# A change to a kernel

A Trainium2 kernel in Tile. Each change is traced through the code before it is run; then its result is given, and at the end why.

## The inputs

From the reference program:

~~~python
kernel_name = 'mk_xattn_seq_d1_seqx_r2_f32fa6'
~~~

The reference program's inputs, by name, type and shape:

~~~text
x: float32 [2, 2048, 640]
ctx_768: float32 [2, 128, 384]
L0_xattn_Wq: float32 [640, 640]
L0_xattn_Wk: float32 [384, 640]
L0_xattn_Wv: float32 [384, 640]
L0_xattn_Wq_ca: float32 [4, 640]
L0_xattn_Wk_ca: float32 [384, 640]
L0_xattn_Wv_ca: float32 [384, 640]
L0_xattn_Wout: float32 [640, 640]
L0_xattn_b_out: float32 [640]
~~~

## The kernel

This version passes the check below. Parts that the changes do not touch are left out, as marked.

~~~python
from contextlib import ExitStack
import concourse.bass as bass
import concourse.tile as tile
from concourse import mybir
from concourse.masks import make_identity
from concourse._compat import with_exitstack
F32 = mybir.dt.float32
AF = mybir.ActivationFunctionType
ALU = mybir.AluOpType
AX = mybir.AxisListType
P = 128
HEADS = 8
T = 4
WITHIN = "within"
class TensorInOrder:
    def __init__(self, tc):
        self.tc, self.us = tc, 0.0
    def matmul(self, out, lhsT, rhs, **kw):
        ins = self.tc.nc.tensor.matmul(out, lhsT, rhs, **kw)
        self.tc.keep_in_program_order(ins)
        n = 1
        for size in rhs.shape[1:]:
            n *= size
        if min(lhsT.shape[0], lhsT.shape[1]) <= 32:
            self.us += (n / 1.2 + 97) / 2e3
        elif min(lhsT.shape[0], lhsT.shape[1]) <= 64:
            self.us += (n / 1.2 + 54) / 1e3
        else:
            self.us += 2 * max(n / 1.2, 109) / 1e3
    def transpose(self, out, in_, ident):
        ins = self.tc.nc.tensor.transpose(out, in_, ident)
        self.tc.keep_in_program_order(ins)
        self.us += 0.109
class Fill:
    def __init__(self, done, *parts):
        self.done, self.parts, self.open, self.us = done, list(parts), False, 0.0
    def add(self, *parts):
        self.parts += parts
    def blocked(self):
        return not self.parts or any(
            not w() if callable(w) else w not in self.done
            for w in getattr(self.parts[0], "needs", ())
        )
    def step(self, pe):
        if self.blocked():
            return False
        before = pe.us
        at = next(self.parts[0], self)
        self.us += pe.us - before
        self.open = at is WITHIN
        if at is self:
            self.parts.pop(0)
        return True
class Stage:
    def __init__(self, done, what, gen, *needs):
        self.done, self.what, self.gen, self.needs = done, what, gen, needs
    def __iter__(self):
        return self
    def __next__(self):
        self.needs = ()
        try:
            return next(self.gen)
        except StopIteration:
            self.done.add(self.what)
            raise
class Slots:
    def __init__(self, done, pool, number):
        self.done, self.pool = done, pool
        self.users = [set() for _ in range(number)]
    def free(self, n):
        return lambda: sum(u <= self.done for u in self.users) >= n
    def tile(self, shape, name, users):
        at = next(i for i, u in enumerate(self.users) if u <= self.done)
        self.users[at] = set(users)
        return self.pool.tile(shape, F32, tag=f"slot{at}", name=name)
class Mix:
    def __init__(self, pe, *fills):
        self.pe, self.fills, self.at = pe, [[f, w, f.us] for f, w in fills], None
    def step(self):
        if self.at is not None and self.at.open:
            return self.at.step(self.pe)
        for f, w, us in sorted(self.fills, key=lambda x: (x[0].us - x[2]) / x[1]):
            if f.step(self.pe):
                self.at = f
                return True
        return False
    def run(self, us=None):
        while us is None or us > 0:
            before = self.pe.us
            if not self.step():
                return 0.0
            if us is not None:
                us -= self.pe.us - before
        return us
    def until(self, done, what):
        while what not in done:
            for f, _, _ in self.fills:
                if any(getattr(p, "what", None) == what for p in f.parts):
                    while self.at is not None and self.at is not f and self.at.open:
                        self.at.step(self.pe)
                    self.at = f
                    if not f.step(self.pe):
                        assert what in done or self.step(), what
                    break
            else:
                assert what in done, what
@with_exitstack
def kernel_body(
# ... lines 109 to 114 left out
    Wv: bass.AP,
    Wq_ca: bass.AP,
    Wk_ca: bass.AP,
    Wv_ca: bass.AP,
    Wout: bass.AP,
    b_out: bass.AP,
    out: bass.AP,
):
    nc = tc.nc
    pe = TensorInOrder(tc)
    B, S, H = x.shape
    NTOK, CAD = enc.shape[1], enc.shape[2]
    NK = NTOK - T
    D = H // HEADS
    NCH = H // P
    NCC = CAD // P
    NST = S // P
    NSB = S // 512
    HALF = H // 2
    SCALE = float(D) ** -0.5
    NUM, DEN = CAD - 1, S - 1
    T1 = T - 1
    Y = HEADS * T1
    D2 = 2 * D
    R = D2 - P
    G = 32
    ONE = Y + T
    const = ctx.enter_context(tc.tile_pool(name="const", bufs=1))
    xrow = ctx.enter_context(tc.tile_pool(name="xrow", bufs=3))
    xqp = ctx.enter_context(tc.tile_pool(name="xqp", bufs=1))
    hbm = ctx.enter_context(tc.tile_pool(name="hbm", bufs=2, space=bass.MemoryType.DRAM))
    done = set()
    slots = Slots(done, xqp, NSB + 1)
    ps_m = ctx.enter_context(tc.tile_pool(name="ps_m", bufs=3, space=bass.MemoryType.PSUM))
    ps_a = ctx.enter_context(tc.tile_pool(name="ps_a", bufs=1, space=bass.MemoryType.PSUM))
    matmul = pe.matmul
    transpose = pe.transpose
    ps_turns = [ps_m]
    ps_turn = [0]
    def mm_tile(name, pool=None):
        if pool is None:
            pool = ps_turns[ps_turn[0] % len(ps_turns)]
            ps_turn[0] += 1
        return pool.tile([P, 512], F32, tag="mm", name=name)
    on = ["A"]
    turn = [0]
    def evacuate(dst, src):
        turn[0] += 1
        if on[0][turn[0] % len(on[0])] == "A":
            nc.scalar.copy(dst, src)
        else:
            nc.vector.tensor_copy(dst, src)
    ident = const.tile([P, P], F32, name="ident")
    make_identity(nc, ident)
    def band(t, pattern, width, base=0):
        nc.gpsimd.memset(t, 1.0)
        nc.gpsimd.affine_select(
            out=t, in_=t, compare_op=ALU.is_ge, fill=0.0,
            base=base, pattern=pattern, channel_multiplier=1,
        )
        nc.gpsimd.affine_select(
            out=t, in_=t, compare_op=ALU.is_ge, fill=0.0,
            base=width - 1 - base, pattern=[[-a, n] for a, n in pattern], channel_multiplier=-1,
        )
    side = const.tile([P, 2], F32, name="side")
    band(side, [[-D, 2]], D)
    quarter = const.tile([P, 4], F32, name="quarter")
    band(quarter, [[-R, 4]], R)
    halves = const.tile([P, 2], F32, name="halves")
    nc.gpsimd.tensor_tensor(halves, quarter[:, :2], quarter[:, 2:], ALU.add)
    ones4 = const.tile([P, 4], F32, name="ones4")
    band(ones4, [[-G, 4]], 1, -ONE)
    ones = const.tile([P, 1], F32, name="ones")
    nc.vector.tensor_reduce(ones, ones4, AX.X, ALU.add)
    VH = 2 * R
    VR = D - VH
    side2 = const.tile([P, 2], F32, name="side2")
    band(side2, [[-VH, 2]], VH)
    eighth = const.tile([P, HEADS], F32, name="eighth")
    band(eighth, [[-VR, HEADS]], VR)
    s2f = const.tile([P, NCC, HEADS, T], F32, name="s2f")
    nc.gpsimd.memset(s2f, 0.0)
    wq_sb = const.tile([P, NCH, H], F32, name="wq_sb")
    wq4 = const.tile([P, NCH, P], F32, name="wq4")
    wout_sb = const.tile([P, NCH, H], F32, name="wout_sb")
    bias_sb = const.tile([P, H], F32, name="bias_sb")
    wyz = const.tile([P, B, 4, 2, G], F32, name="wyz")
    wyz4 = const.tile([P, B, 4, G], F32, name="wyz4")
    nc.gpsimd.memset(wyz, 0.0)
    nc.gpsimd.memset(wyz4, 0.0)
    kpad = const.tile([P, B, 3 * 4, NK], F32, name="kpad")
    vpad = [const.tile([P, HEADS, VH + 2 * VR], F32, name=f"vpad_{b}") for b in range(B)]
    y_sb = const.tile([P, NST, HEADS, G], F32, name="y_sb")
    w2_sb = const.tile([B * HEADS * T, H], F32, name="w2_sb")
    p2pad = const.tile([P, NCC, B, HEADS, T], F32, name="p2pad")
    cap = ctx.enter_context(tc.tile_pool(name="cap", bufs=1))
    small = ctx.enter_context(tc.tile_pool(name="small", bufs=3))
    sp_stack = ExitStack()
    sp = sp_stack.enter_context(tc.tile_pool(name="setup", bufs=1))
    STEPS = P * NUM // DEN + 1
    steps = sp.tile([P, NST, STEPS], F32, name="steps")
    nc.gpsimd.memset(steps, 1.0)
    first = sp.tile([P, NST], F32, name="first")
    for st in range(NST):
        q0 = st * P * NUM // DEN
        nc.vector.memset(first[:, st : st + 1], float(q0))
        nc.gpsimd.affine_select(
            out=steps[:, st], in_=steps[:, st], compare_op=ALU.is_ge, fill=0.0,
            base=NUM * P * st - DEN * (q0 + 1), pattern=[[-DEN, STEPS]], channel_multiplier=NUM,
        )
    counted = sp.tile([P, NST], F32, name="counted")
    nc.vector.tensor_reduce(counted, steps, AX.X, ALU.add)
    nc.vector.tensor_tensor(counted, counted, first, ALU.add)
    query = const.tile([P, NST], mybir.dt.uint32, name="query")
    nc.vector.tensor_copy(query, counted)
    ctx_sb = sp.tile([NTOK, B, CAD], F32, name="ctx_sb")
    nc.sync.dma_start(ctx_sb, enc.rearrange("b t c -> t b c"))
    wqca_sb = sp.tile([T, H], F32, name="wqca_sb")
    nc.sync.dma_start(wqca_sb, Wq_ca)
    def by_chunk(t):
        g = t.rearrange("p (c d) -> p c d", c=4)
        return g[:, :, :P], g[:, :, P:]
    def load_x(b, st, name):
        t = xrow.tile([P, H], F32, tag="x", name=f"{name}_{b}_{st}")
        nc.sync.dma_start(t, x[b, st * P : (st + 1) * P, :])
        return t
    def block_rows(name):
        return xrow.tile([P, 4 * H], F32, tag="xz", name=name, bufs=1)
    ca0 = const.tile([P, 2, CAD], F32, name="ca0")
    def load_ca(b):
        nc.gpsimd.memset(ca0, 0.0)
        for g in range(4):
            for u in range(2):
                row = G * g + Y
                nc.gpsimd.dma_start(ca0[row : row + T, u, :], enc[b, NK:, :])
    load_ca(0)
    def load_grouped(dst, w):
        nc.sync.dma_start(dst[:, :4, :], w.rearrange("(c r) n -> r c n", c=4)[:P])
        for g in range(4):
            nc.sync.dma_start(dst[R * g : R * (g + 1), 4, :], w[D2 * g + P : D2 * (g + 1), :])
    w_c = {}
    def load_w(name, w):
        w_c[name] = sp.tile([P, NCC, H], F32, tag="w", name=f"w_{name}", bufs=3)
        nc.sync.dma_start(w_c[name], w.rearrange("(c p) n -> p c n", p=P))
    rows_of = block_rows("xz").rearrange("p (k n) -> p k n", k=4)
    for st in range(4):
        most, rest = by_chunk(x[0, st * P : (st + 1) * P, :])
        t = rows_of[:, st]
        nc.sync.dma_start(t[:, : 4 * P].rearrange("p (c d) -> p c d", c=4), most)
        nc.sync.dma_start(t[:, 4 * P :].rearrange("p (g d) -> p g d", g=4), rest)
        if st == 2:
            load_grouped(wq_sb, Wq)
    load_w("kca", Wk_ca)
    load_w("k", Wk)
    def columns(t, last):
        nc.vector.tensor_copy(
            last.rearrange("p n (g d) -> p n g d", g=4),
            t.rearrange("p n (g d) -> p n g d", g=4)[:, :, :, P:],
        )
        return lambda i, c: t[:, i, D2 * c : D2 * c + P] if c < 4 else last[:, i, :]
    ctxT = sp.tile([P, NCC, B, NTOK], F32, name="ctxT")
    caT = sp.tile([P, NCC, B * T], F32, name="caT")
    wqcaT = sp.tile([P, NCH, T], F32, name="wqcaT")
    def setup_first():
        for cc in range(NCC):
            pt = mm_tile(f"pt_ctx_{cc}")
            for b in range(B):
                transpose(
                    pt[:, b * NTOK : (b + 1) * NTOK], ctx_sb[:, b, cc * P : (cc + 1) * P], ident
                )
            evacuate(ctxT[:, cc, :, :].rearrange("p b t -> p (b t)"), pt[:, : B * NTOK])
        nc.vector.tensor_copy(
            caT.rearrange("p c (b t) -> p c b t", b=B), ctxT[:, :, :, NK:]
        )
        pw = mm_tile("pt_wqca")
        rest = sp.tile([T, P], F32, name="wqca_rest")
        nc.vector.tensor_copy(rest.rearrange("p (g d) -> p g d", g=4), by_chunk(wqca_sb)[1])
        for c in range(NCH):
            src = wqca_sb[:, D2 * c : D2 * c + P] if c < 4 else rest
            transpose(pw[:, c * T : (c + 1) * T], src, ident[:T, :T])
        nc.vector.tensor_copy(wqcaT.rearrange("p c t -> p (c t)"), pw[:, : NCH * T])
        spread_yz(wqcaT.rearrange("p (c x) t -> p c x t", x=1).to_broadcast([P, NCH, B, T]), Y)
    def spread_yz(w, k0):
        k1 = k0 + w.shape[3]
        for b in range(B):
            for j in range(2):
                nc.vector.tensor_scalar(
                    wyz[:, b, :, j, k0:k1], w[:, :4, b, :], side[:, j : j + 1], None, ALU.mult
                )
                nc.vector.tensor_scalar(
                    wyz4[:, b, 2 * j + 1, k0:k1], w[:, 4, b, :], halves[:, j : j + 1], None,
                    ALU.mult,
                )
    wq_of = columns(wq_sb, wq4)
    def setup_a2():
        mask = sp.tile([P, NCH, HEADS], F32, tag="mask", name="mask")
# ... lines 311 to 314 left out
        kca_of = columns(w_c["kca"], sp.tile([P, NCC, P], F32, tag="w4", name="kca4"))
        p2 = mm_tile("p2_kca")
# ... lines 317 to 327 left out
        flat = sp.tile([P, NCH, B, T], F32, name="flat_kca")
        nc.vector.tensor_copy(flat.rearrange("p c b t -> p (c b t)"), p2[:, : NCH * B * T])
        diff = sp.tile([P, NCH, B, T1], F32, name="diff_kca")
# ... lines 331 to 333 left out
        blk = sp.tile([P, NCH, B, HEADS, T1], F32, tag="blk", name="blk_kca")
# ... lines 335 to 342 left out
        for i in range(NCH):
            wqT = sp.tile([P, NCH, P], F32, tag="wqT", name=f"wqT_{i}", bufs=2)
# ... lines 345 to 366 left out
    def setup_keys():
        load_w("v", Wv)
        k_of = columns(w_c["k"], sp.tile([P, NCC, P], F32, tag="w4", name="k4"))
        for c in range(NCH):
# ... lines 371 to 380 left out
            for i in range(2 if c < 4 else 4):
                of = side[:, i : i + 1] if c < 4 else quarter[:, i : i + 1]
                nc.vector.tensor_scalar(kpad[:, :, 2 * c + i, :], pk3, of, None, ALU.mult)
            yield
    def setup_values():
        by_head = Wout.rearrange("(c j d) n -> j d c n", c=4, j=2)
        for j in range(2):
            nc.sync.dma_start(wout_sb[VH * j : VH * (j + 1), :4, :], by_head[j, :VH])
        for h in range(HEADS):
            nc.sync.dma_start(
                wout_sb[VR * h : VR * (h + 1), 4, :], Wout[D * h + VH : D * (h + 1), :]
            )
        nc.sync.dma_start(bias_sb, b_out[None, :].to_broadcast([P, H]))
        vca = sp.tile([B * T, NCH * P], F32, name="vca")
        def spread(dst, src, u):
            s4 = src.rearrange("p (h d) -> p h d", h=4)
            d4 = dst[:, 4 * u : 4 * u + 4, :]
            evacuate(d4[:, :, :VH], s4[:, :, :VH])
            for j in range(2):
                evacuate(
                    d4.rearrange("p (g j) d -> p g j d", j=2)[
                        :, :, j, VH + VR * j : VH + VR * (j + 1)
                    ],
                    s4.rearrange("p (g j) d -> p g j d", j=2)[:, :, j, VH:],
                )
        for u in range(2):
            pv = mm_tile(f"pvca_{u}")
            for cc in range(NCC):
                matmul(
                    pv[: B * T, :HALF],
                    caT[:, cc, :],
                    w_c["vca"][:, cc, u * HALF : (u + 1) * HALF],
                    start=(cc == 0),
                    stop=(cc == NCC - 1),
                )
            s4 = pv[: B * T, :HALF].rearrange("p (h d) -> p h d", h=4)
            evacuate(
                vca[:, : 4 * P].rearrange("p (h d) -> p h d", d=VH)[:, 4 * u : 4 * u + 4],
                s4[:, :, :VH],
            )
            evacuate(
# ... lines 422 to 425 left out
        pt = mm_tile("pt_vca")
# ... lines 427 to 431 left out
        vcaT = sp.tile([P, NCH, B, T], F32, name="vcaT")
        evacuate(vcaT.rearrange("p c b t -> p (c b t)"), pt[:, : NCH * B * T])
        mask = sp.tile([P, NCH, HEADS], F32, tag="mask", name="mask_v")
# ... lines 435 to 438 left out
        blk = sp.tile([P, NCH, B, HEADS, T], F32, tag="blk", name="blk_vca")
        for b in range(B):
            nc.vector.tensor_tensor(
                blk[:, :, b, :, :],
                vcaT[:, :, b, :].unsqueeze(2).to_broadcast([P, NCH, HEADS, T]),
                mask.unsqueeze(3).to_broadcast([P, NCH, HEADS, T]),
                ALU.mult,
            )
        yield
        for b in range(B):
            nc.gpsimd.memset(vpad[b], 0.0)
            for u in range(2):
                pv = mm_tile(f"pv_{b}_{u}")
                for cc in range(NCC):
                    matmul(
                        pv[:, :HALF],
                        ctxT[:, cc, b, :],
                        w_c["v"][:, cc, u * HALF : (u + 1) * HALF],
                        start=(cc == 0),
                        stop=(cc == NCC - 1),
                    )
                spread(vpad[b][:NK], pv[:NK, :HALF], u)
                yield
        for u in range(2):
            pw = mm_tile(f"pw2_{u}")
            for c in range(NCH):
                matmul(
                    pw[: B * HEADS * T, :HALF],
                    blk[:, c, :, :, :].rearrange("p b h t -> p (b h t)"),
                    wout_sb[:, c, u * HALF : (u + 1) * HALF],
                    start=(c == 0), stop=(c == NCH - 1),
                )
            evacuate(w2_sb[:, u * HALF : (u + 1) * HALF], pw[: B * HEADS * T, :HALF])
            yield
    late = ExitStack()
    pools = {}
    def open_late():
        for name, bufs in (("ea", 2), ("prod", 1), ("e", 2), ("ht", 5), ("eb", 1), ("pT", 1)):
            pools[name] = late.enter_context(tc.tile_pool(name=f"p_{name}", bufs=bufs))
    xt = {}
    blocks = [(b, sb) for b in range(B) for sb in range(NSB)]
    yz_of, o2_of, q_of, e_of, pT_of, early_of = {}, {}, {}, {}, {}, {}
    def x_tile(b, sb, again):
        users = [] if again else [("yz", b, sb)]
        users += [("q", b, sb)] if again or b == 0 else []
        t = slots.tile([P, 4, NCH, P], f"xt_{b}_{sb}", users)
        for kind in ("q",) if again else ("q", "yz") if b == 0 else ("yz",):
            xt[kind, b, sb] = t
        return t
    def x_first():
        t = x_tile(0, 0, False)
        flat = t.rearrange("p k c s -> p (k c s)")
        for n in range(4 * NCH):
            k, c = divmod(n, NCH)
            if n % 4 == 0:
                pt = mm_tile(f"pt_x_{n // 4}")
            transpose(
                pt[:, n % 4 * P : (n % 4 + 1) * P], rows_of[:, k, c * P : (c + 1) * P], ident
            )
            if n % 4 == 3:
                evacuate(flat[:, (n - 3) * P : (n + 1) * P], pt)
    def x_block(b, sb, again=False):
        t = x_tile(b, sb, again)
        xi = block_rows(f"xi_{b}_{sb}")
        most = xi[:, : 4 * 4 * P].rearrange("p (c r a) -> p c r a", c=4, a=R)
        rest = xi[:, 4 * 4 * P :].rearrange("p (r a) -> p r a", a=R)
        v = x[b, 512 * sb : 512 * (sb + 1), :].rearrange("(r s) (c d) -> s c r d", s=R, c=4)
        for i in range(4):
            rows = slice(R * i, R * (i + 1))
            nc.sync.dma_start(most[rows], v[:, :, :, R * i : R * (i + 1)])
            nc.sync.dma_start(rest[rows], v[:, i, :, P:])
        for k in range(4):
            nc.vector.transpose(
                t[:, k, :4], most[:, :, 4 * k : 4 * (k + 1)].rearrange("p c r a -> p c (r a)")
            )
        nc.vector.transpose(t[:, :, 4], rest.rearrange("p (k r) a -> p k (r a)", k=4))
        yield
    def yz_block(b, sb):
        t = xt["yz", b, sb]
        yz = yz_of[b, sb] = cap.tile([P, 2, 512], F32, tag="yz", name=f"yz_{b}_{sb}", bufs=NSB + 1)
# ... lines 519 to 543 left out
    def maxima(b, sq, mx, sb, gap):
        yz = yz_of[b, sb]
        for ct in range(NCC):
            for u in range(2):
                q4 = sq.tile([P, 4, 512], F32, tag="sq", name=f"s1_{b}_{sb}_{ct}_{u}")
# ... lines 549 to 560 left out
    def less_maxima(b, mx):
        mt = pools["ea"].tile([P, NCC, 2, P], F32, tag="ea", name=f"mt_{b}")
        nc.gpsimd.memset(mt, 0.0)
        mt_cols = mt.rearrange("p a j (g k) -> p (a j) g k", k=32)[:, :, :, ONE]
        nc.vector.tensor_reduce(mt_cols, mx.rearrange("p a j g s -> p (a j) g s"), AX.X, ALU.max)
        yield 1.0
        for j in range(2):
            pm = mm_tile(f"pm_{b}_{j}")
            for ct in range(NCC):
                transpose(pm[:, ct * P : (ct + 1) * P], mt[:, ct, j, :], ident)
            nc.vector.tensor_tensor(ca0[:, j, :], ca0[:, j, :], pm[:, :CAD], ALU.subtract)
        yield 1.0
    def contraction(b, sq, gap):
        prod = pools["prod"].tile([P, NCC, 2, 4, Y], F32, tag="prod", name=f"prod_{b}")
        for j in range(2):
            acc = mm_tile(f"acc_{b}_{j}", ps_a)
            def contract(st, e):
                for g in range(4):
                    matmul(
                        acc[32 * g : 32 * (g + 1), :CAD],
                        y_sb[:, st, 4 * j + g, :],
                        e[:, g, :],
                        start=(st == 0),
                        stop=(st == NST - 1),
                    )
            last = None
            for st in range(NST):
                q4 = sq.tile([P, 4, 512], F32, tag="sq", name=f"s2_{b}_{j}_{st}")
# ... lines 589 to 596 left out
                e = pools["ea"].tile([P, 4, CAD], F32, tag="ea", name=f"ea_{b}_{j}_{st}")
# ... lines 598 to 603 left out
            accs = pools["ea"].tile([P, 4, CAD], F32, tag="ea", name=f"accs_{b}_{j}")[:, 0, :]
# ... lines 605 to 607 left out
            for ct in range(NCC):
                transpose(pt[:, ct * P : (ct + 1) * P], accs[:, ct * P : (ct + 1) * P], ident)
            p4 = pt[:, :CAD].rearrange("p (a g k) -> p a g k", a=NCC, g=4)
            r = small.tile([P, NCC, 4], F32, tag="r1", name=f"r1_{b}_{j}")
            nc.vector.reciprocal(r, p4[:, :, :, ONE])
            nc.vector.tensor_tensor(
                prod[:, :, j, :, :], p4[:, :, :, :Y],
                r.unsqueeze(3).to_broadcast([P, NCC, 4, Y]), ALU.mult,
            )
            yield 0.0
        if b + 1 < B:
            load_ca(b + 1)
        for ct in range(NCC):
            nc.vector.tensor_reduce(
                s2f[:, ct, :, 1:],
                prod[:, ct, :, :, :].rearrange("p j g (h t) -> p h t (j g)", t=T1),
                AX.X, ALU.add,
            )
        N = NCC * HEADS
        s2 = s2f.rearrange("p a h t -> p (a h) t")
        m2 = small.tile([P, N], F32, tag="m2", name=f"m2_{b}", bufs=1)
        nc.vector.tensor_reduce(m2, s2, AX.X, ALU.max)
        p2 = small.tile([P, N, T], F32, tag="p2", name=f"p2_{b}", bufs=1)
        nc.vector.tensor_tensor(p2, s2, m2.unsqueeze(2).to_broadcast([P, N, T]), ALU.subtract)
        nc.scalar.activation(p2, p2, AF.Exp, scale=SCALE)
        r2 = small.tile([P, N], F32, tag="r2", name=f"r2_{b}", bufs=1)
        nc.vector.tensor_reduce(r2, p2, AX.X, ALU.add)
        nc.vector.reciprocal(r2, r2)
        nc.gpsimd.memset(p2pad, 0.0)
        nc.vector.tensor_tensor(
            p2pad[:, :, b], p2.rearrange("p (a h) t -> p a h t", a=NCC),
            r2.rearrange("p (a h) -> p a h", a=NCC).unsqueeze(3).to_broadcast([P, NCC, HEADS, T]),
            ALU.mult,
        )
        pt = mm_tile(f"pt_p2_{b}")
        yield 3.0
        for ct in range(NCC):
            transpose(
                pt[: B * HEADS * T, ct * P : (ct + 1) * P],
                p2pad[:, ct].rearrange("p b h t -> p (b h t)"), ident,
            )
        p2T = pools["ea"].tile([P, 4, CAD], F32, tag="ea", name=f"p2T_{b}")[: B * HEADS * T, 0, :]
        nc.scalar.copy(p2T, pt[: B * HEADS * T, :CAD])
        yield 1.5
        o2_of[b] = hbm.tile([CAD, H], F32, tag=f"o2_{b}", name=f"o2_{b}", bufs=1)
        for ct in range(NCC):
            o2 = xrow.tile([P, H], F32, tag="x", name=f"o2_{b}_{ct}")
            for u in range(2):
                cols = slice(u * HALF, (u + 1) * HALF)
                po = mm_tile(f"po2_{b}_{ct}_{u}")
                matmul(
                    po[:, :HALF], p2T[:, ct * P : (ct + 1) * P], w2_sb[:, cols],
                    start=True, stop=True,
                )
                nc.vector.tensor_tensor(o2[:, cols], po[:, :HALF], bias_sb[:, cols], ALU.add)
            nc.sync.dma_start(o2_of[b][ct * P : (ct + 1) * P, :], o2)
            yield 1.5
        done.add(("o2", b))
    def room(n):
        q_of[n] = slots.tile([P, NCH, 512], f"q_{n}", [("s", 2 * n), ("s", 2 * n + 1)])
        yield from ()
    def queries(n, chunks):
        t = xt["q", *blocks[n]]
        if n not in q_of:
            yield from room(n)
        for c in chunks:
            pq = mm_tile(f"pq_{n}_{c}")
            for i in range(NCH):
                matmul(
                    pq, wq_of(i, c), t[:, :, i, :],
                    start=(i == 0), stop=(i == NCH - 1),
                )
                if i < NCH - 1:
                    yield WITHIN
            evacuate(q_of[n][:, c, :], pq)
            yield
    def tiles(m):
        b, m = divmod(m, NST // 2)
        return [(b, 2 * m + k) for k in range(2)]
    def scores(m):
        q = q_of[m // 2]
        for b, st in tiles(m):
            rows = slice(st % 4 * P, (st % 4 + 1) * P)
            e = pools["e"].tile([P, HEADS, NTOK], F32, tag="e", name=f"p_{b}_{st}")
            for u in range(2):
                sc = mm_tile(f"sc_{b}_{st}_{u}")
                for i, c in enumerate((2 * u, 2 * u + 1, 4)):
                    to = sc[:, : 4 * NK].rearrange("p (i j k) -> p i j k", i=2, j=2)
                    n0 = 2 * c if c < 4 else 2 * (4 + u)
                    matmul(
                        to[:, i, :, :] if c < 4 else to[:, :, 1, :],
                        q[:, c, rows],
                        kpad[:, b, n0 : n0 + 2, :],
                        start=(i == 0),
                        stop=(i == 2),
                        skip_group_check=True,
                    )
                s4 = sc[:, : 4 * NK].rearrange("p (h k) -> p h k", k=NK)
                m = small.tile([P, 4], F32, tag="m", name=f"m_{b}_{st}_{u}")
                nc.vector.tensor_reduce(m, s4, AX.X, ALU.max)
                nc.vector.tensor_tensor(
                    e[:, 4 * u : 4 * u + 4, :NK], s4,
                    m.unsqueeze(2).to_broadcast([P, 4, NK]), ALU.subtract,
                )
                if u == 0:
                    yield
            et = e[:, :, :NK]
            nc.scalar.activation(et, et, AF.Exp, scale=SCALE)
            nc.gpsimd.memset(e[:, :, NK:], 0.0)
            r = small.tile([P, HEADS], F32, tag="r", name=f"r_{b}_{st}")
            nc.vector.tensor_reduce(r, et, AX.X, ALU.add)
            nc.vector.reciprocal(r, r)
            nc.gpsimd.tensor_tensor(et, et, r.unsqueeze(2).to_broadcast([P, HEADS, NK]), ALU.mult)
            e_of[b, st] = e
            yield
    def turned(m):
        eb = pools["eb"].tile([P, 4, 2, HEADS, R], F32, tag="eb", name=f"eb_{m}")
        for k, at in enumerate(tiles(m)):
            nc.vector.transpose(eb[:, :, k], e_of.pop(at).rearrange("p h (j b) -> p j h b", j=4))
        kept = hbm.tile([P, 4, 2 * HEADS * R], F32, tag="hbm", name=f"kept_{m}")
        nc.sync.dma_start(kept, eb.rearrange("p j k h a -> p j (k h a)"))
        pT = pT_of[m] = pools["pT"].tile([P, 4, 2, HEADS, R], F32, tag="pT", name=f"pT_{m}")
        by_keys = kept.rearrange("(i b) j n -> j b i n", i=4)
        for j in range(4):
            nc.sync.dma_start(
                pT[R * j : R * (j + 1)].rearrange("p i k h a -> p i (k h a)"), by_keys[j]
            )
        yield
    def values(m):
        N = 2 * P
        b = tiles(m)[0][0]
        xr = [load_x(b, tiles(m)[0][1], "xo")]
        pT = pT_of.pop(m)
        hsT = []
        for c0, n in ((0, 2), (2, 2), (4, 1)):
            ph = mm_tile(f"ph_{m}_{c0}")
            for k in range(n):
                for h in (2 * (c0 + k), 2 * (c0 + k) + 1) if c0 < 4 else ():
                    half = slice(VH * (h % 2), VH * (h % 2 + 1))
                    matmul(
                        ph[half, k * N : (k + 1) * N], vpad[b][:, h, :VH], pT[:, :, :, h, :].rearrange("p i k a -> p k i a"),
                        start=True, stop=True, skip_group_check=True,
                    )
            for h in (0, 2, 4, 6, 1, 3, 5, 7) if c0 == 4 else ():
                quarter = slice(R * (h // 2), R * (h // 2 + 1))
                matmul(
                    ph[quarter, :N], vpad[b][:, h, VH:], pT[:, :, :, h, :].rearrange("p i k a -> p k i a"),
                    start=(h % 2 == 0), stop=(h % 2 == 1), skip_group_check=True,
                )
            t = pools["ht"].tile([P, n * N], F32, tag=f"ht{n}", name=f"hsT_{m}_{c0}", bufs=2)
            evacuate(t, ph[:, : n * N])
            hsT += [t[:, k * N : (k + 1) * N] for k in range(n)]
            yield
        for k, (b, st) in enumerate(tiles(m)):
            rows = slice(k * P, (k + 1) * P)
            if k == 0:
                xr.append(load_x(b, st + 1, "xo"))
            whole = ("o2", b) in done
            if whole:
                add_second(xr[k], b, st)
            for u in range(2):
                cols = slice(u * HALF, (u + 1) * HALF)
                po = mm_tile(f"po_{b}_{st}_{u}")
                for c in range(NCH):
                    matmul(
                        po[:, :HALF], hsT[c][:, rows], wout_sb[:, c, cols],
                        start=(c == 0), stop=(c == NCH - 1),
                    )
                    if c == 2:
                        yield WITHIN
                nc.vector.tensor_tensor(xr[k][:, cols], xr[k][:, cols], po[:, :HALF], ALU.add)
                yield
            if ("o2", b) in done:
                if not whole:
                    add_second(xr[k], b, st)
                nc.sync.dma_start(out[b, st * P : (st + 1) * P, :], xr[k])
            else:
                early_of[b, st] = hbm.tile([P, H], F32, tag="early", name=f"early_{b}_{st}", bufs=8)
                nc.sync.dma_start(early_of[b, st], xr[k])
    def add_second(t, b, st):
        nc.gpsimd.indirect_dma_start(
            out=t, out_offset=None, in_=o2_of[b],
            in_offset=bass.IndirectOffsetOnAxis(ap=query[:, st : st + 1], axis=0),
            compute_op=ALU.add,
        )
    def completed(b, st):
        t = xrow.tile([P, H], F32, tag="x", name=f"xe_{b}_{st}")
        nc.sync.dma_start(t, early_of.pop((b, st)))
        add_second(t, b, st)
        nc.sync.dma_start(out[b, st * P : (st + 1) * P, :], t)
        yield
    def stage(what, gen, *needs):
        return Stage(done, what, gen, *needs)
    def pair(first, second):
        live = [first, second]
        while live:
            for g in list(live):
                at = WITHIN
                while at is WITHIN:
                    at = next(g, live)
                    if at is live:
                        live.remove(g)
                    else:
                        yield at
    def chain(*parts):
        for p in parts:
            yield from p
    def weave(main, fill):
        due = 0.0
        for gap in main:
            due = fill.run(due + gap)
    mx_of = {}
    sq_stack = ExitStack()
    sq = sq_stack.enter_context(tc.tile_pool(name="ps_sq", bufs=1, space=bass.MemoryType.PSUM))
    units = B * NST // 2
    def begin(b):
        mx_of[b] = small.tile([P, NCC, 2, 4, NSB], F32, tag="mx", name=f"mx_{b}", bufs=1)
    def ahead(m):
        parts, needs = [], []
        if m + 1 < units:
            parts.append(turned(m + 1))
        if m + 2 < units:
            parts.append(stage(("s", m + 2), scores(m + 2)))
        n = m // 2 + 2
        if NSB <= n < len(blocks):
            if m % 2 == 0:
                parts.insert(0, room(n))
                parts.append(queries(n, (0, 1, 2)))
                needs += [("again", *blocks[n]), slots.free(1)]
            else:
                parts.append(stage(("q", *blocks[n]), queries(n, (3, 4))))
        return stage(("t", m), pair(chain(*parts), values(m)), *needs)
    setup_first()
    begin(0)
    x_first()
    def adapter_stages(kind, b, sb, *needs):
        gen = x_block(b, sb) if kind == "x" else yz_block(b, sb)
        return stage((kind, b, sb), gen, *needs)
    def early(n):
        needs = [("x", *blocks[n])] if n else []
        return stage(("q", *blocks[n]), queries(n, range(NCH)), slots.free(1), *needs)
    own = Fill(
        done,
        adapter_stages("x", 0, 1),
        stage("keys", setup_keys()),
        adapter_stages("yz", 0, 1, ("half", 0, 0)),
        adapter_stages("x", 0, 2),
        stage("values", setup_values()),
        adapter_stages("yz", 0, 2, ("half", 0, 1)),
        adapter_stages("x", 0, 3),
        adapter_stages("yz", 0, 3, ("half", 0, 2)),
    )
    text = Fill(done, *[early(n) for n in range(NSB)])
    Mix(pe, (text, 1)).run(5.0)
    fill = Mix(pe, (own, 1), (text, 1))
    weave(setup_a2(), fill)
    own.parts.insert(0, adapter_stages("yz", 0, 0))
    for sb in range(NSB):
        fill.until(done, ("yz", 0, sb))
        weave(maxima(0, sq, mx_of[0], sb, 3.0), fill)
    fill.until(done, "values")
    sp_stack.close()
    open_late()
    text.add(
        stage(("s", 0), scores(0)), stage("turned", turned(0)), stage(("s", 1), scores(1)),
        *[ahead(m) for m in range(units)],
    )
    weave(less_maxima(0, mx_of[0]), fill)
    ps_turns[:] = [ps_m]
    on[0] = "D"
    own.add(adapter_stages("x", 1, 0, slots.free(1), ("q", *blocks[NSB - 1])))
    weave(contraction(0, sq, 2.0), fill)
    begin(1)
    on[0] = "A"
    ps_turns[:] = [ps_m, ps_m, ps_m, ps_a]
    own.add(adapter_stages("yz", 1, 0), *[stage("early", completed(*at)) for at in early_of])
    for sb in range(1, NSB):
        own.add(
            adapter_stages("x", 1, sb, slots.free(1)),
            adapter_stages("yz", 1, sb, ("half", 1, sb - 1)),
        )
    again = Fill(done, *[stage(("again", 1, sb), x_block(1, sb, True), slots.free(2)) for sb in range(NSB)])
    fill = Mix(pe, (own, 1), (text, 1), (again, 1))
    for sb in range(NSB):
        fill.until(done, ("yz", 1, sb))
        weave(maxima(1, sq, mx_of[1], sb, 4.8), fill)
    weave(less_maxima(1, mx_of[1]), fill)
    ps_turns[:] = [ps_m]
    on[0] = "AD"
    weave(contraction(1, sq, 2.0), fill)
    own.add(*[stage("early", completed(*at)) for at in early_of])
    sq_stack.close()
    ps_rest = ctx.enter_context(tc.tile_pool(name="ps_r", bufs=4, space=bass.MemoryType.PSUM))
# ... lines 901 to 904 left out
_INS = [
# ... lines 906 to 908 left out
_OUTS = [((2, 2048, 640), "float32")]
def kernel(**inputs):
# ... lines 911 to 917 left out
    for name in _INS:
        a = _np.ascontiguousarray(inputs[name])
        arrays[f"in_{name}_dram"] = a
        args.append(nc.dram_tensor(f"in_{name}_dram", a.shape, _mybir.dt.from_np(a.dtype), kind="ExternalInput").ap())
    for i, (shape, dtype) in enumerate(_OUTS):
        dt = _mybir.dt.from_np(_np.dtype(dtype))
        args.append(nc.dram_tensor(f"out_{i}_dram", shape, dt, kind="ExternalOutput").ap())
# ... lines 925 to 930 left out
~~~

## The check

Each version is built for the chip and then run in the instruction-level simulator with its race detector on. The run must end, and the outputs must be finite and agree with the reference within bounds. A version can fail by a data race, a semaphore race, a deadlock, NaN or inf, wrong values, a read of memory that it has not written, or a refusal by the build. The simulator fills memory that was never written with NaN and refuses most reads of bytes that still belong to an earlier tile. Tile gives a tile its slot at its first write; tiles of one tag take their slots in the order in which the code first writes them, while other ready work may be reordered; a deadlock over slots is found when the kernel is built. The race detector takes semaphore waits and drains, with what follows from them, as order. Queue order serves between TensorE's matmuls and transposes, except in the row-tile case below; on another engine it does not order a compute instruction's write after an earlier compute instruction's read, whatever the distance. It also counts as data races, when nothing orders them, two engines on one PSUM bank and 32-partition quadrant, reads included; two matmuls from different row tiles of one tiling mode into one bank and quadrant; and two Pool instructions in which different Q7 cores both read or both write the same 16 partitions, the cores being counted from each operand's start partition. A wait on an engine's compute instruction covers its earlier compute instructions. Most reads of SBUF or PSUM bytes last written under another tensor's name are refused, padding included.

## Change 1, to the kernel above

~~~diff
--- before.py
+++ after.py
@@ -140,13 +140,15 @@
     G = 32
     ONE = Y + T
     const = ctx.enter_context(tc.tile_pool(name="const", bufs=1))
-    xrow = ctx.enter_context(tc.tile_pool(name="xrow", bufs=3))
+    xrow = ctx.enter_context(tc.tile_pool(name="xrow", bufs=4))
     xqp = ctx.enter_context(tc.tile_pool(name="xqp", bufs=1))
     hbm = ctx.enter_context(tc.tile_pool(name="hbm", bufs=2, space=bass.MemoryType.DRAM))
     done = set()
     slots = Slots(done, xqp, NSB + 1)
     ps_m = ctx.enter_context(tc.tile_pool(name="ps_m", bufs=3, space=bass.MemoryType.PSUM))
     ps_a = ctx.enter_context(tc.tile_pool(name="ps_a", bufs=1, space=bass.MemoryType.PSUM))
+    def dma(out, in_):
+        tc.keep_in_program_order(nc.sync.dma_start(out, in_))
     matmul = pe.matmul
     transpose = pe.transpose
     ps_turns = [ps_m]
@@ -197,7 +199,6 @@
     wq_sb = const.tile([P, NCH, H], F32, name="wq_sb")
     wq4 = const.tile([P, NCH, P], F32, name="wq4")
     wout_sb = const.tile([P, NCH, H], F32, name="wout_sb")
-    bias_sb = const.tile([P, H], F32, name="bias_sb")
     wyz = const.tile([P, B, 4, 2, G], F32, name="wyz")
     wyz4 = const.tile([P, B, 4, G], F32, name="wyz4")
     nc.gpsimd.memset(wyz, 0.0)
@@ -205,8 +206,9 @@
     kpad = const.tile([P, B, 3 * 4, NK], F32, name="kpad")
     vpad = [const.tile([P, HEADS, VH + 2 * VR], F32, name=f"vpad_{b}") for b in range(B)]
     y_sb = const.tile([P, NST, HEADS, G], F32, name="y_sb")
-    w2_sb = const.tile([B * HEADS * T, H], F32, name="w2_sb")
-    p2pad = const.tile([P, NCC, B, HEADS, T], F32, name="p2pad")
+    N2 = B * HEADS * T
+    w2_sb = const.tile([N2 + 1, H], F32, name="w2_sb")
+    p2pad = const.tile([P, NCC, N2 + 1], F32, name="p2pad")
     cap = ctx.enter_context(tc.tile_pool(name="cap", bufs=1))
     small = ctx.enter_context(tc.tile_pool(name="small", bufs=3))
     sp_stack = ExitStack()
@@ -228,15 +230,15 @@
     query = const.tile([P, NST], mybir.dt.uint32, name="query")
     nc.vector.tensor_copy(query, counted)
     ctx_sb = sp.tile([NTOK, B, CAD], F32, name="ctx_sb")
-    nc.sync.dma_start(ctx_sb, enc.rearrange("b t c -> t b c"))
+    dma(ctx_sb, enc.rearrange("b t c -> t b c"))
     wqca_sb = sp.tile([T, H], F32, name="wqca_sb")
-    nc.sync.dma_start(wqca_sb, Wq_ca)
+    dma(wqca_sb, Wq_ca)
     def by_chunk(t):
         g = t.rearrange("p (c d) -> p c d", c=4)
         return g[:, :, :P], g[:, :, P:]
     def load_x(b, st, name):
         t = xrow.tile([P, H], F32, tag="x", name=f"{name}_{b}_{st}")
-        nc.sync.dma_start(t, x[b, st * P : (st + 1) * P, :])
+        dma(t, x[b, st * P : (st + 1) * P, :])
         return t
     def block_rows(name):
         return xrow.tile([P, 4 * H], F32, tag="xz", name=name, bufs=1)
@@ -249,19 +251,19 @@
                 nc.gpsimd.dma_start(ca0[row : row + T, u, :], enc[b, NK:, :])
     load_ca(0)
     def load_grouped(dst, w):
-        nc.sync.dma_start(dst[:, :4, :], w.rearrange("(c r) n -> r c n", c=4)[:P])
+        dma(dst[:, :4, :], w.rearrange("(c r) n -> r c n", c=4)[:P])
         for g in range(4):
-            nc.sync.dma_start(dst[R * g : R * (g + 1), 4, :], w[D2 * g + P : D2 * (g + 1), :])
+            dma(dst[R * g : R * (g + 1), 4, :], w[D2 * g + P : D2 * (g + 1), :])
     w_c = {}
     def load_w(name, w):
         w_c[name] = sp.tile([P, NCC, H], F32, tag="w", name=f"w_{name}", bufs=3)
-        nc.sync.dma_start(w_c[name], w.rearrange("(c p) n -> p c n", p=P))
+        dma(w_c[name], w.rearrange("(c p) n -> p c n", p=P))
     rows_of = block_rows("xz").rearrange("p (k n) -> p k n", k=4)
     for st in range(4):
         most, rest = by_chunk(x[0, st * P : (st + 1) * P, :])
         t = rows_of[:, st]
-        nc.sync.dma_start(t[:, : 4 * P].rearrange("p (c d) -> p c d", c=4), most)
-        nc.sync.dma_start(t[:, 4 * P :].rearrange("p (g d) -> p g d", g=4), rest)
+        dma(t[:, : 4 * P].rearrange("p (c d) -> p c d", c=4), most)
+        dma(t[:, 4 * P :].rearrange("p (g d) -> p g d", g=4), rest)
         if st == 2:
             load_grouped(wq_sb, Wq)
     load_w("kca", Wk_ca)
@@ -385,12 +387,12 @@
     def setup_values():
         by_head = Wout.rearrange("(c j d) n -> j d c n", c=4, j=2)
         for j in range(2):
-            nc.sync.dma_start(wout_sb[VH * j : VH * (j + 1), :4, :], by_head[j, :VH])
+            dma(wout_sb[VH * j : VH * (j + 1), :4, :], by_head[j, :VH])
         for h in range(HEADS):
-            nc.sync.dma_start(
+            dma(
                 wout_sb[VR * h : VR * (h + 1), 4, :], Wout[D * h + VH : D * (h + 1), :]
             )
-        nc.sync.dma_start(bias_sb, b_out[None, :].to_broadcast([P, H]))
+        dma(w2_sb[N2:, :], b_out[None, :])
         vca = sp.tile([B * T, NCH * P], F32, name="vca")
         def spread(dst, src, u):
             s4 = src.rearrange("p (h d) -> p h d", h=4)
@@ -463,12 +465,12 @@
             pw = mm_tile(f"pw2_{u}")
             for c in range(NCH):
                 matmul(
-                    pw[: B * HEADS * T, :HALF],
+                    pw[:N2, :HALF],
                     blk[:, c, :, :, :].rearrange("p b h t -> p (b h t)"),
                     wout_sb[:, c, u * HALF : (u + 1) * HALF],
                     start=(c == 0), stop=(c == NCH - 1),
                 )
-            evacuate(w2_sb[:, u * HALF : (u + 1) * HALF], pw[: B * HEADS * T, :HALF])
+            evacuate(w2_sb[:N2, u * HALF : (u + 1) * HALF], pw[:N2, :HALF])
             yield
     late = ExitStack()
     pools = {}
@@ -477,7 +479,8 @@
             pools[name] = late.enter_context(tc.tile_pool(name=f"p_{name}", bufs=bufs))
     xt = {}
     blocks = [(b, sb) for b in range(B) for sb in range(NSB)]
-    yz_of, o2_of, q_of, e_of, pT_of, early_of = {}, {}, {}, {}, {}, {}
+    yz_of, o2_of, q_of, e_of, pT_of, xr_of, early_of = {}, {}, {}, {}, {}, {}, {}
+    whole = set()
     def x_tile(b, sb, again):
         users = [] if again else [("yz", b, sb)]
         users += [("q", b, sb)] if again or b == 0 else []
@@ -505,8 +508,8 @@
         v = x[b, 512 * sb : 512 * (sb + 1), :].rearrange("(r s) (c d) -> s c r d", s=R, c=4)
         for i in range(4):
             rows = slice(R * i, R * (i + 1))
-            nc.sync.dma_start(most[rows], v[:, :, :, R * i : R * (i + 1)])
-            nc.sync.dma_start(rest[rows], v[:, i, :, P:])
+            dma(most[rows], v[:, :, :, R * i : R * (i + 1)])
+            dma(rest[rows], v[:, i, :, P:])
         for k in range(4):
             nc.vector.transpose(
                 t[:, k, :4], most[:, :, 4 * k : 4 * (k + 1)].rearrange("p c r a -> p c (r a)")
@@ -634,8 +637,10 @@
         nc.vector.tensor_reduce(r2, p2, AX.X, ALU.add)
         nc.vector.reciprocal(r2, r2)
         nc.gpsimd.memset(p2pad, 0.0)
+        nc.gpsimd.memset(p2pad[:, :, N2:], 1.0)
+        n2 = b * HEADS * T
         nc.vector.tensor_tensor(
-            p2pad[:, :, b], p2.rearrange("p (a h) t -> p a h t", a=NCC),
+            p2pad[:, :, n2 : n2 + HEADS * T].rearrange("p a (h t) -> p a h t", t=T), p2.rearrange("p (a h) t -> p a h t", a=NCC),
             r2.rearrange("p (a h) -> p a h", a=NCC).unsqueeze(3).to_broadcast([P, NCC, HEADS, T]),
             ALU.mult,
         )
@@ -643,15 +648,15 @@
         yield 3.0
         for ct in range(NCC):
             transpose(
-                pt[: B * HEADS * T, ct * P : (ct + 1) * P],
-                p2pad[:, ct].rearrange("p b h t -> p (b h t)"), ident,
-            )
-        p2T = pools["ea"].tile([P, 4, CAD], F32, tag="ea", name=f"p2T_{b}")[: B * HEADS * T, 0, :]
-        nc.scalar.copy(p2T, pt[: B * HEADS * T, :CAD])
+                pt[: N2 + 1, ct * P : (ct + 1) * P], p2pad[:, ct], ident,
+            )
+        p2T = pools["ea"].tile([P, 4, CAD], F32, tag="ea", name=f"p2T_{b}")[: N2 + 1, 0, :]
+        nc.scalar.copy(p2T, pt[: N2 + 1, :CAD])
         yield 1.5
         o2_of[b] = hbm.tile([CAD, H], F32, tag=f"o2_{b}", name=f"o2_{b}", bufs=1)
         for ct in range(NCC):
-            o2 = xrow.tile([P, H], F32, tag="x", name=f"o2_{b}_{ct}")
+            o2 = pools["ea"].tile([P, 4, CAD], F32, tag="ea", name=f"o2_{b}_{ct}")
+            o2 = o2.rearrange("p g k -> p (g k)")[:, :H]
             for u in range(2):
                 cols = slice(u * HALF, (u + 1) * HALF)
                 po = mm_tile(f"po2_{b}_{ct}_{u}")
@@ -659,8 +664,8 @@
                     po[:, :HALF], p2T[:, ct * P : (ct + 1) * P], w2_sb[:, cols],
                     start=True, stop=True,
                 )
-                nc.vector.tensor_tensor(o2[:, cols], po[:, :HALF], bias_sb[:, cols], ALU.add)
-            nc.sync.dma_start(o2_of[b][ct * P : (ct + 1) * P, :], o2)
+                evacuate(o2[:, cols], po[:, :HALF])
+            dma(o2_of[b][ct * P : (ct + 1) * P, :], o2)
             yield 1.5
         done.add(("o2", b))
     def room(n):
@@ -725,18 +730,27 @@
         for k, at in enumerate(tiles(m)):
             nc.vector.transpose(eb[:, :, k], e_of.pop(at).rearrange("p h (j b) -> p j h b", j=4))
         kept = hbm.tile([P, 4, 2 * HEADS * R], F32, tag="hbm", name=f"kept_{m}")
-        nc.sync.dma_start(kept, eb.rearrange("p j k h a -> p j (k h a)"))
+        dma(kept, eb.rearrange("p j k h a -> p j (k h a)"))
+        for _ in range(3):
+            yield
         pT = pT_of[m] = pools["pT"].tile([P, 4, 2, HEADS, R], F32, tag="pT", name=f"pT_{m}")
         by_keys = kept.rearrange("(i b) j n -> j b i n", i=4)
         for j in range(4):
-            nc.sync.dma_start(
-                pT[R * j : R * (j + 1)].rearrange("p i k h a -> p i (k h a)"), by_keys[j]
-            )
+            dma(pT[R * j : R * (j + 1)].rearrange("p i k h a -> p i (k h a)"), by_keys[j])
+        yield
+    def residual(m):
+        xr_of[m] = [load_x(b, st, "xo") for b, st in tiles(m)]
+        yield
+        yield
+        if ("o2", tiles(m)[0][0]) in done:
+            for t, at in zip(xr_of[m], tiles(m)):
+                add_second(t, *at)
+            whole.add(m)
         yield
     def values(m):
         N = 2 * P
         b = tiles(m)[0][0]
-        xr = [load_x(b, tiles(m)[0][1], "xo")]
+        xr = xr_of.pop(m)
         pT = pT_of.pop(m)
         hsT = []
         for c0, n in ((0, 2), (2, 2), (4, 1)):
@@ -760,11 +774,6 @@
             yield
         for k, (b, st) in enumerate(tiles(m)):
             rows = slice(k * P, (k + 1) * P)
-            if k == 0:
-                xr.append(load_x(b, st + 1, "xo"))
-            whole = ("o2", b) in done
-            if whole:
-                add_second(xr[k], b, st)
             for u in range(2):
                 cols = slice(u * HALF, (u + 1) * HALF)
                 po = mm_tile(f"po_{b}_{st}_{u}")
@@ -778,12 +787,12 @@
                 nc.vector.tensor_tensor(xr[k][:, cols], xr[k][:, cols], po[:, :HALF], ALU.add)
                 yield
             if ("o2", b) in done:
-                if not whole:
+                if m not in whole:
                     add_second(xr[k], b, st)
-                nc.sync.dma_start(out[b, st * P : (st + 1) * P, :], xr[k])
+                dma(out[b, st * P : (st + 1) * P, :], xr[k])
             else:
                 early_of[b, st] = hbm.tile([P, H], F32, tag="early", name=f"early_{b}_{st}", bufs=8)
-                nc.sync.dma_start(early_of[b, st], xr[k])
+                dma(early_of[b, st], xr[k])
     def add_second(t, b, st):
         nc.gpsimd.indirect_dma_start(
             out=t, out_offset=None, in_=o2_of[b],
@@ -792,14 +801,14 @@
         )
     def completed(b, st):
         t = xrow.tile([P, H], F32, tag="x", name=f"xe_{b}_{st}")
-        nc.sync.dma_start(t, early_of.pop((b, st)))
+        dma(t, early_of.pop((b, st)))
         add_second(t, b, st)
-        nc.sync.dma_start(out[b, st * P : (st + 1) * P, :], t)
+        dma(out[b, st * P : (st + 1) * P, :], t)
         yield
     def stage(what, gen, *needs):
         return Stage(done, what, gen, *needs)
-    def pair(first, second):
-        live = [first, second]
+    def together(*live):
+        live = list(live)
         while live:
             for g in list(live):
                 at = WITHIN
@@ -823,9 +832,9 @@
     def begin(b):
         mx_of[b] = small.tile([P, NCC, 2, 4, NSB], F32, tag="mx", name=f"mx_{b}", bufs=1)
     def ahead(m):
-        parts, needs = [], []
+        parts, needs, more = [], [], []
         if m + 1 < units:
-            parts.append(turned(m + 1))
+            more = [turned(m + 1), residual(m + 1)]
         if m + 2 < units:
             parts.append(stage(("s", m + 2), scores(m + 2)))
         n = m // 2 + 2
@@ -836,7 +845,7 @@
                 needs += [("again", *blocks[n]), slots.free(1)]
             else:
                 parts.append(stage(("q", *blocks[n]), queries(n, (3, 4))))
-        return stage(("t", m), pair(chain(*parts), values(m)), *needs)
+        return stage(("t", m), together(*more, chain(*parts), values(m)), *needs)
     setup_first()
     begin(0)
     x_first()
@@ -869,7 +878,8 @@
     sp_stack.close()
     open_late()
     text.add(
-        stage(("s", 0), scores(0)), stage("turned", turned(0)), stage(("s", 1), scores(1)),
+        stage(("s", 0), scores(0)), stage("turned", together(turned(0), residual(0))),
+        stage(("s", 1), scores(1)),
         *[ahead(m) for m in range(units)],
     )
     weave(less_maxima(0, mx_of[0]), fill)
~~~

### Trace

1. The diff in order.
- `xrow` goes from 3 to 4 bufs (tag `x`; `xz` keeps its own `bufs=1`).
- A new `dma` issues on sync and passes the instruction to `tc.keep_in_program_order`. Every printed `nc.sync.dma_start` becomes `dma`.
- `bias_sb` goes. `w2_sb` becomes [N2+1, H], with the bias DMAed to row N2. `p2pad` becomes [P, NCC, N2+1].
- contraction: a second memset of 1.0, a sliced write to `p2pad`, a transpose to N2+1 rows, `p2T` of N2+1 rows, `o2` tiles moved from tag `x` to tag `ea`, and `evacuate` in place of the add.
- `turned`: three bare yields between the `kept` DMA and the `pT` loads.
- New `residual(m)` loads both `xr` tiles ahead, may add o2, and records `whole`. `values` pops `xr_of`.
- `pair` becomes `together`. `ahead(m)` runs `turned(m+1)` and `residual(m+1)` beside the chain and `values(m)`. `turned(0)` gets `residual(0)` beside it.

2. Sizes. H=640, S=2048, B=2, HEADS=8, so D=80, D2=160, R=32, NSB=4, NST=16, units=16 and N2=64. Tag `x` grows by 2560 bytes per partition, and `bias_sb` returns 2560. `p2pad` grows by 4 bytes per chunk. The growth is small, so it likely fits.

3. Bias through the matmul: is row 64 written, and do the operands fit? `dma(w2_sb[N2:, :], b_out[None, :])` writes row 64, and `evacuate(w2_sb[:N2, ...])` writes rows 0 to 63, both inside the "values" stage. `fill.until(done, "values")` traces them before contraction. `p2pad[:, :, N2:]` is 1.0, so transposed row 64 is all ones, and K=65 adds the bias once. The two memsets are Pool writes from start partition 0 with the same core split, and Tile orders their overlap. VectorE then writes columns n2 to n2+31, which end by 63. Output `pt[:65]` stays in PSUM, written by TensorE and read by ScalarE. This closes.

4. `o2` in tag `ea`, two bufs: can `p2T` and `o2` wait on each other? `p2T` holds one slot through the loop. `o2_b_0` takes the other and frees it after its DMA to DRAM; `o2_b_1` takes that slot. The DMA that frees it is traced before the next `o2` is first written, so the wait looks back only. The width `[:, :H]` needs 4*CAD >= 640; CAD is 384, so that holds. Parts of contraction are left out. Nothing printed fails here.

5. `pT`, one buf: does `turned(m+1)` load it while `values(m)` still reads it, with the DMA now held in order? `together` takes one non-WITHIN step per generator per round, `turned` first. Round 1 does `kept`; rounds 2 and 3 are bare; round 4 writes `pT`. `values(m)` reads `pT` in rounds 1 to 3, one per `c0`, so all reads are traced before round 4's DMA. `for _ in range(3): yield` closes it. `eb` and `e` are also safe: round 1's `turned` pops the `e` tiles before the chain's `scores(m+2)` writes new ones.

6. Tag `x`, four bufs: how many tiles are live at once? Users are `load_x` ("xo") and `completed` ("xe"). In `ahead(m)`, `xr[m]` (two tiles) was loaded one stage earlier. Round 1 runs `residual(m+1)`, loading two more: four live. The tiles of m-1 were last touched by a DMA already traced. `xr[m][0]` is last used by `dma(out...)` or `dma(early_of...)` after both its u steps, in round 6 (three `c0` rounds, two u rounds, then the DMA on the next resume). From round 1 to round 6 all four slots belong to tiles whose last access comes later in the code. Alone, text fits exactly.

7. Can `completed` be traced in that window? It writes a fifth tile: `t = xrow.tile(... tag="x" ...)`, `dma(t, early_of.pop((b, st)))`. It sits in `own`, queued after contraction(0) behind `yz(1,0)`, with no needs, and Mix interleaves `own` with `text`.
 Does `early_of` have entries? During contraction(0) o2 is not done, so each finished `values` puts its tiles there. `ahead(4)` has n=4 and needs ("again", 1, 0), whose Fill exists only after contraction(0). So text can finish t0 to t3 at most: eight tiles, matching `bufs=8`.

8. The case where text is parked at t4. Live: `xr[4]` only, two tiles. The new Mix starts all three counts from zero. `fill.until(done, ("yz", 1, 0))` charges the yz cost to `own`. Text is then preferred but blocked; `again` is next. s0 to s5 are done, so the q_0 to q_2 slots are free and `slots.free(2)` holds. `x_block(1,0,True)` runs in two steps, and text then enters t4. Step 1 is `turned(5)`, step 2 is `residual(5)` loading two tiles (four live), and both cost 0.
 Text continues until its us passes that of `own`. The cost to round 6 is roughly: four score halves about 5 us, two query chunks about 8.5 us, the ph matmuls about 3.4 us and the k=0 outputs about 5.3 us, so some 22 us. yz_block is partly left out; one 512-column block with 32-wide weights would plausibly take about 5 us. So `own` becomes the smallest well before round 6, and `completed` is stepped with four tiles live.
 If text stands inside an earlier unit instead, the same window covers most of each stage. Only stepping at a stage boundary or after round 6 would avoid it.

9. What does that fifth tile wait for? Its first write is the xe load. It needs a slot held by `xr[4]` or `xr[5]`. The earliest release is after `dma(out[...], xr[0])` for m=4, traced later. Both go through `dma`, so `keep_in_program_order` holds the out DMA behind the xe load. The load waits for the slot, the slot for the out DMA, and the out DMA for the load: a cycle. The old code had at most two `xr` tiles plus one `xe` or one `o2` in three bufs, and no held DMA order, so it fitted.

10. Could the loads instead overwrite silently? No: a slot is given only on release, so the result is a wait that never ends, found while building.

11. `whole`: is o2 added exactly once? `residual` adds both tiles and marks m; `values` adds only when `m not in whole`. If o2 completes between the two, the later branch adds; if not, `completed` does. The loads, adds and later VectorE adds are Tile dependencies on the same tiles. This closes.

12. Weighing. Bias, `pT`, `ea` and the o2 adds hold on the printed lines. The fault is tag `x`: prefetch raises the live count to four of four bufs, `completed` adds a fifth in between, and ordered DMAs stop the releasing store from overtaking. The timing rests on the Mix estimate, since yz_block and contraction are partly unseen, but the window is wide. The forecast is a slot deadlock found at build time.

Verdict before the run: it deadlocks (chance of passing: 14 in 100).

### Result

The version deadlocked.

~~~text
DeadlockException: Deadlock detected!
Tile xe_0_0_1941 (needed by I-1942, InstDMACopy from kernel.py::151) is waiting for a slot of tag 'x' of pool 'xrow' (bufs=4); all of that tag's slots are held by xo_0_6_1634, xo_0_7_1636, xo_0_8_1909, xo_0_9_1911.
If the tiles on a line above must be live at the same time, raise bufs= for their tag or give some of them another tag.
  line 935, in kernel: with _tile.TileContext(nc) as tc:
~~~

## Trying a fix

Steps 6, 7 and 9 found this fault: `xe_0_0` is the fifth tile of tag `x`. The holders `xo_0_6` to `xo_0_9` are the tiles of units 3 and 4, so text stood inside stage t3, the earlier-unit case at the end of step 8.

~~~diff
--- before.py
+++ after.py
@@ -801,5 +801,5 @@
         )
     def completed(b, st):
-        t = xrow.tile([P, H], F32, tag="x", name=f"xe_{b}_{st}")
+        t = pools["ea"].tile([P, H], F32, tag="ea", name=f"xe_{b}_{st}")
         dma(t, early_of.pop((b, st)))
         add_second(t, b, st)
~~~

Tag `x` then holds only the four prefetched tiles. `completed` runs whole in one step, after one contraction and before the next `less_maxima`, when no printed line keeps an `ea` tile live, so its slot waits look back only. No SBUF is added if 4*CAD is at least 640. The risks are left-out `ea` use in `maxima`, `late` closed too soon, and a later fault in batch 1 that this deadlock hid. Chance of passing: 82 in 100.

The patched version passed the check.

The run confirms that `xe` outside tag `x` ends the deadlock, with nothing further behind it in the check; it was not made on a chip. The patch cures the fault for the check and keeps the prefetch. It gives up `completed`'s share of tag `x`: its loads now take turns on the two `ea` buffers. That `maxima` leaves `ea` alone and `late` closes late enough were guesses at left-out lines, which the pass supports.

## Why change 1 failed

A load held in program order cannot wait for a slot whose releasing access is held behind it; here that access is a store later in the code, also issued through `dma`. Tiles of a tag that must be live together each need a buffer, or another tag, as the message says. Before the change `values` loaded its own two tiles, so two plus one `xe` fitted the three slots of tag `x`. In `ea` each `xe` is stored within its own step and the other `ea` tiles have their last access in earlier code, so its slot needs no later code.

On a chip. The build stops while the instructions are being ordered, so no program exists and nothing reaches a chip.

The trace in hindsight. Steps 6, 7 and 9 decided it: four live tiles, `completed` as the fifth, and the releasing store traced later.

False in step 9 are "a slot held by `xr[4]` or `xr[5]`" and "for m=4": the slots were held by `xr[3]` and `xr[4]`, and the first release comes in unit 3. Step 8 took text to be parked at t4. Its fallback, an earlier unit, is what happened.

Step 8's microsecond sums rested on a guess about the partly printed `yz_block`. The result settles that `completed` does land inside the window, and that the wait is found while building.

To carry over. When a change loads a unit's tiles one unit ahead, count the live tiles of that tag at every point where another interleaved stage can take one, and check that at least one slot is free or has a release that does not have to come after the new tile's first write, by a dependency or by an order that the code holds.
